# A change to a kernel

A Trainium2 kernel in raw Bass. Each change is traced through the code before it is run; then its result is given, and at the end why.

## The inputs

From the reference program:

~~~python
kernel_name = 'mk_gnn_resnorm_d2_gnn_r32_7e04f8'
~~~

The reference program's inputs, by name, type and shape:

~~~text
x: float32 [3125, 128]
src: int32 [53125]
dst: int32 [53125]
edge_attr_64: float32 [53125, 64]
L0_gnn_Wq: float32 [128, 128]
L0_gnn_bq: float32 [128]
L0_gnn_Wk: float32 [128, 128]
L0_gnn_bk: float32 [128]
L0_gnn_Wv: float32 [128, 128]
L0_gnn_bv: float32 [128]
L0_gnn_Wo: float32 [128, 128]
L0_gnn_bo: float32 [128]
L0_gnn_g1: float32 [128]
L0_gnn_b1: float32 [128]
L0_gnn_g2: float32 [128]
L0_gnn_b2: float32 [128]
L0_gnn_W1: float32 [128, 512]
L0_gnn_bf1: float32 [512]
L0_gnn_W2: float32 [512, 128]
L0_gnn_bf2: float32 [128]
L1_gnn_Wq: float32 [128, 128]
L1_gnn_bq: float32 [128]
L1_gnn_Wk: float32 [128, 128]
L1_gnn_bk: float32 [128]
L1_gnn_Wv: float32 [128, 128]
L1_gnn_bv: float32 [128]
L1_gnn_We: float32 [64, 128]
L1_gnn_Wskip: float32 [128, 128]
L1_gnn_bskip: float32 [128]
L1_gnn_g1: float32 [128]
L1_gnn_b1: float32 [128]
L1_gnn_g2: float32 [128]
L1_gnn_b2: float32 [128]
L1_gnn_Wf1: float32 [128, 512]
L1_gnn_bf1: float32 [512]
L1_gnn_Wf2: float32 [512, 128]
L1_gnn_bf2: float32 [128]
~~~

## The kernel

This version passes the check below. Parts that the changes do not touch are left out, as marked.

~~~python
from contextlib import ExitStack
import concourse.bass as bass
from concourse import mybir
F32 = mybir.dt.float32
BF16 = mybir.dt.bfloat16
I32 = mybir.dt.int32
U32 = mybir.dt.uint32
U8 = mybir.dt.uint8
ACT = mybir.ActivationFunctionType
ALU = mybir.AluOpType
AX = mybir.AxisListType
ENG = mybir.EngineType
ds = bass.ds
P = 128
N = 3125
E = 53125
D = 128
H = 8
C = D // H
FF = 512
ED = 64
NB = 26
NP = NB * P
J = 16
G = 26
T = J * G
EP = T * P
CH = G * P
TK = 4
TP = T // TK
BW = 10 * D
BIG = 3e38
START = 32
EPS = 1e-5
SLOTS = 3
ROW = 2 * (J + 1)
def build(nc, a, out):
# ... lines 38 to 43 stand in the diff
        def sb(name, shape, dt=F32):
            return ctx.enter_context(nc.sbuf_tensor(name, shape, dt))
        def sem(name):
            return ctx.enter_context(nc.semaphore(name))
        X = sb("X", [P, NP])
        Y = sb("Y", [P, NP])
        QT = sb("QT", [P, NP + P])
        AGG = sb("AGG", [P, NP + P])
        KV = sb("KV", [P, SLOTS, J, 2 * D])
        OHT = sb("OHT", [P, 2, 2, 8 * P])
# ... lines 54 to 60 stand in the diff
        GA = sb("GA", [P, SLOTS, P + 1], BF16)
        GF = sb("GF", [P, SLOTS, P], BF16)
        minus_big = sb("minus_big", [P, 1])
        idx = sb("idx", [P, SLOTS, J], U32)
        rel_edge = sb("rel_edge", [P, T])
        block_row = sb("block_row", [1, T], I32)
        first_row = sb("first_row", [1, T], I32)
# ... lines 68 to 73 left out
        dsel = sb("dsel", [P, J])
        ones = sb("ones", [1, P])
        ones3 = sb("ones3", [3, P], BF16)
        Wp = [sb("Wp0", [P, 3 * D]), sb("Wp1", [P, 4 * D])]
        BIAS = sb("BIAS", [3, BW], BF16)
        Bp = [BIAS[:, 0:3 * D], BIAS[:, 3 * D:7 * D]]
# ... lines 80 to 86 stand in the diff
        gb = sb("gb", [P, 4])
        GB = sb("GB", [P, 4, D])
        MEAN = sb("MEAN", [P, NB])
        RS = sb("RS", [P, NB])
# ... lines 91 to 104 left out
        gates = sb("gates", [P, ROW])
        max_row = sb("max_row", [P, ROW])
        mrow = sb("mrow", [P, ROW])
        max_before = sb("max_before", [P, 32])
        sum_rows = sb("sum_rows", [P, 2 * ROW])
        zrow = sb("zrow", [P, ROW])
        sum_before = sb("sum_before", [P, 32])
        RCD = sb("RCD", [P, J])
        RCS = sb("RCS", [P, SLOTS, J])
        PC = sb("PC", [P, 4])
        PS = [ctx.enter_context(nc.psum_tensor(f"PS{b}", [P, 512], F32)) for b in range(8)]
        xn = [TMP[:, k * D:(k + 1) * D] for k in range(2)]
        hN = [TMP[:, 256 + k * D:256 + (k + 1) * D] for k in range(2)]
        hT = [TMP[:, 512 + k * P:512 + (k + 1) * P] for k in range(2)]
        kv_out = [KV[:, 0, k, :] for k in range(4)]
        gT = [KV[:, 1, 2 * k:2 * k + 2, :].rearrange("p a (b n) -> p (a b) n", b=2) for k in range(2)]
        kv_flat = KV[:, :, :, :].rearrange("p s j d -> p (s j d)")
        pr_flat = PR[:, :, :].rearrange("p a n -> p (a n)")
# ... lines 123 to 130 stand in the diff
        dstC = prep[0:TP, 512:1026].bitcast(I32)
        srcC = prep[0:TP, 1026:1538].bitcast(I32)
        relC = prep[0:TP, 1538:1794].bitcast(BF16)
        blkC = prep[0:TP, 1794:1798].bitcast(I32)
        firstC, samerC, loopC, sameC = [prep[0:TP, 1798 + n * P:1798 + (n + 1) * P].bitcast(U8) for n in range(4)]
        countC = prep[0:TP, 2310:2822]
        passC = prep[0:TP, 2822:2826]
        seen_rows, pass_rows, own_seen = [prep[0:TP, 2832 + n * 420:2832 + n * 420 + T + 1] for n in range(3)]
# ... lines 139 to 148 stand in the diff
        gain_at_d = PS[6][:, P:P + J]
# ... lines 150 to 157 stand in the diff
            shift_made out_made out2_made bias_made bias_step warmed x_summed x_shifted x_out batch_step
            oht_ready oht2_step oht2_ready qe_ready prod_done e_ready e_used l_ready lt_ready
            fwd_done bwd_done max_turned carry_row max_kept max_back shift_done d_ready exp_ready
            gain_done weight_done sum_done total_done sums_turned zrow_done sums_kept sums_back zin_done z_done inv_done
            alpha_done rc_done rcd_done at_ready rce_ready rcs_ready oh_ready pv_ready agg_ready
            pc_ready act_col count_turned ga_ready
            """.split()
        S.update((n, sem(n)) for n in counts)
        def values(row, at, n, engine, most):
            return nc.values_load_multi_w_load_instructions(row[0:1, ds(at, n)], engines=(engine,), min_val=0, max_val=most,
# ... lines 168 to 189 left out
        def done(name, n):
            return S[name], n + START
        def rounds(f, eng):
            f(0, 0, soft=False, sums=False)
# ... lines 194 to 200 left out
            f(26, 26, logits=False, more=False)
            f(27, 27, logits=False, soft=False, more=False)
        kv_stored = [sem(f"kv_stored{k}") for k in range(4)]
# ... lines 204 to 209 stand in the diff
            def __init__(self, eng, name):
                self.eng, self.s, self.n = eng, S[name], 0
            def run(self, ins):
# ... lines 213 to 217 left out
        def _(sp):
# ... lines 219 to 228 left out
            sp.dma_start(prev_dst, a["dst_ends"][0]).then_inc(S["gates_in"], 16)
            sp.dma_start(last_dst, a["dst_ends"][1]).then_inc(S["gates_in"], 16)
            sp.dma_start(first_row[:, :], row(a["dst_first"])).then_inc(S["block_loaded"], 16)
            sp.wait_ge(*done("rel_made", 2))
            sp.dma_start(flat(rel_dram).rearrange("(p n) -> p n", p=TP), relC).then_inc(S["rel_stored"], 16)
            sp.dma_start(flat(block_dram).rearrange("(p n) -> p n", p=TP), blkC).then_inc(S["rel_stored"], 16)
            sp.wait_ge(*done("gate_made", 3))
            sp.dma_start(gate_dram, gate_rows).then_inc(S["gate_stored"], 16)
            sp.wait_ge(*done("loops_step", 13))
            for n, gate in enumerate((firstC, samerC, loopC, sameC)):
                sp.dma_start(bass.AP(edge_gates.tensor, n * CH, [[P, G], [TK * 4 * CH, J // TK], [4 * CH, TK], [1, P]]),
# ... lines 240 to 243 left out
            for h in range(H):
                sp.dma_start(GATES[h * J:(h + 1) * J, 0:4 * CH], edge_gates.rearrange("j a n -> j (a n)")).then_inc(S["edges_loaded"], 16)
            sp.wait_ge(S["gate_stored"], 16)
            for l in range(2):
                def store(n, k):
                    sp.wait_ge(*done("kv_copied", n + (l * NB + 1)))
                    sp.sem_inc(S["sp_go"], 1)
                    sp.dma_start(kv_table[ds(n * P, P), :], kv_out[k]).then_inc(kv_stored[k], 16)
                def stored(n, k):
                    sp.wait_ge(kv_stored[k], n * 4 + (16 - 4 * k + 16 * kv_uses[k] * l))
                    sp.sem_inc(S["kv_free"], 1)
                def indices(n, c, i=0):
# ... lines 256 to 258 left out
                    sp.sem_inc(S["sp_go"], 1)
                    sp.dma_start(idx[:, s, :], a["src_batch"][ds(n, 1), :, :].rearrange("a p j -> (a p) j")).then_inc(idx_loaded[s], 16)
                def places(n):
                    sp.wait_ge(*done("oht_ready", n * 2 + 2 * G * l))
                    sp.wait_ge(*done("oht2_ready", n * 2 + 2 * G * l))
                    sp.sem_inc(S["sp_go"], 1)
                    sp.dma_start(REL[:, :], rel_dram[ds(n, 1), :].broadcast_to([P, J * P])).then_inc(S["rel_loaded"], 16)
                def row_gates(n):
# ... lines 267 to 276 stand in the diff
                places(0)
                row_gates(0)
# ... lines 279 to 284 stand in the diff
                    if c + 3 < G:
# ... lines 286 to 303 stand in the diff
                    sp.wait_ge(*done("out_made", b1))
                else:
                    sp.wait_ge(*done("out2_made", (NB if b1 == full else b1) - DVE_OUT))
                sp.dma_start(out[b0 * P:b1 * P, :].rearrange("(b p) d -> p b d", p=P),
                             Y[:, b0 * P:b1 * P].rearrange("p (b d) -> p b d", b=b1 - b0)).then_inc(S["out_stored"], 16)
            sp.dma_start(out[full * P:N, :], Y[0:N - full * P, full * P:(full + 1) * P]).then_inc(S["out_stored"], 16)
            sp.wait_ge(S["out_stored"], 80)
# ... lines 311 to 316 stand in the diff
            g.memset(ident[:, :], 0.0).then_inc(S["consts_made"], 1)
            g.memset(hsel[:, :], 1.0).then_inc(S["consts_made"], 1)
            g.memset(max_row[:, :], 0.0).then_inc(S["consts_made"], 1)
            g.memset(sum_rows[:, :], 0.0).then_inc(S["consts_made"], 1)
            g.memset(SUG[:, :], 0.0).then_inc(S["consts_made"], 1)
            g.memset(QT[:, NP:NP + P], 0.0).then_inc(S["consts_made"], 1)
            g.memset(minus_big[:, :], -BIG).then_inc(S["consts_made"], 1)
            pool.wait_ge(*done("consts_made", 10))
            g.affine_select(out=ident[:, :], in_=ident[:, :], compare_op=ALU.not_equal, fill=1.0,
                            base=0, pattern=[[-1, P]], channel_multiplier=1).then_inc(S["consts_made"], 1)
            by_head = hsel[:, :].rearrange("p (h c) -> p h c", h=H)
            g.affine_select(out=by_head, in_=by_head, compare_op=ALU.is_ge, fill=0.0,
                            base=0, pattern=[[-C, H], [0, C]], channel_multiplier=1).then_inc(S["consts_made"], 1)
            g.iota(iota_row[:, :], pattern=[[1, P]], base=0, channel_multiplier=0,
                   allow_small_or_imprecise_dtypes=True).then_inc(S["consts_made"], 1)
            g.iota(minus_part[:, :], pattern=[[-P, 2]], base=0, channel_multiplier=-1,
                   allow_small_or_imprecise_dtypes=True).then_inc(S["consts_made"], 1)
            g.iota(iota_part[:, :], pattern=[[P, 2]], base=0, channel_multiplier=1,
                   allow_small_or_imprecise_dtypes=True).then_inc(S["consts_made"], 1)
            pool.wait_ge(*done("consts_made", 12))
            g.affine_select(out=by_head, in_=by_head, compare_op=ALU.is_ge, fill=0.0,
                            base=C - 1, pattern=[[C, H], [0, C]], channel_multiplier=-1).then_inc(S["consts_made"], 1)
            g.memset(own_tiles, 1.0).then_inc(S["gates_made"], 1)
            g.memset(SAME[:, CH:CH + 4], 0).then_inc(S["gates_made"], 1)
            by_tile = own_tiles.rearrange("p (q k) -> p q k", k=TK)
            pool.wait_ge(*done("gates_made", 1))
            g.affine_select(out=by_tile, in_=by_tile, compare_op=ALU.is_equal, fill=0.0,
                            base=0, pattern=[[-1, TP], [0, TK]], channel_multiplier=1).then_inc(S["gates_made"], 1)
            g.memset(AGG[:, :], 0.0).then_inc(S["gates_made"], 1)
            pool.wait_ge(S["weights_loaded"], 16 * WEIGHTS)
            for l in range(2):
                if l:
                    def keep(n, k):
                        pool.wait_ge(*done("xn_ready", n + (2 * NB + 1)))
                        pool.sem_inc(S["pool_go"], 1)
                        g.tensor_copy(X[:, ds(n * P, P)], xn[k]).then_inc(S["x_kept"], 1)
# ... lines 353 to 355 left out
                def gather(n, c, i=0):
                    s, u = c % SLOTS, i + (c // SLOTS + 1 + uses[c % SLOTS] * l)
                    pool.wait_ge(idx_loaded[s], u * 16)
                    for hh in range(2):
                        pool.wait_ge(*done("agg_ready", n * 4 + (4 * G * l + 2 * hh + 2 - 4 * SLOTS)))
                        pool.sem_inc(S["pool_go"], 1)
                        for j in range(hh * 8, hh * 8 + 8):
                            g.indirect_dma_start(KV[:, s, j, :], None, kv_table,
                                                 bass.IndirectOffsetOnAxis(ap=idx[:, s, j:j + 1], axis=0)).then_inc(gathered[s][hh], 16)
# ... lines 365 to 369 left out
                if l:
                    x3 = X[:, :].rearrange("p (n d) -> p n d", n=NB)
                    g.tensor_tensor(x3, x3, GB[:, 3, :].unsqueeze(1).broadcast_to([P, NB, D]), ALU.add).then_inc(S["x_shifted"], 1)
                if l == 0:
                    def sum_residuals(n, k):
                        pool.wait_ge(*done("res_ready", n + 1))
                        at = ds(n * P, P)
                        pool.sem_inc(S["pool_go"], 1)
                        g.tensor_tensor(X[:, at], X[:, at], Y[:, at], ALU.add).then_inc(S["x_summed"], 1)
                    blocks(pool, sum_residuals)
                else:
                    def affine(n, k):
                        at = ds(n * P, P)
                        pool.wait_ge(*done("xn_ready", n + (3 * NB + 1)))
                        pool.sem_inc(S["pool_go"], 1)
                        g.tensor_tensor(Y[:, at], Y[:, at], GB[:, 0, :], ALU.mult).then_inc(S["ln_affine"], 1)
                        pool.wait_ge(*done("ln_affine", n * 3 + 1))
                        pool.wait_ge(*done("tp_ready", n + (3 * NB - 1)))
                        pool.sem_inc(S["pool_go"], 1)
                        g.tensor_tensor(hN[k], Y[:, at], GB[:, 1, :], ALU.add).then_inc(S["ln_affine"], 1)
                        pool.wait_ge(*done("ln_affine", n * 3 + 2))
                        pool.sem_inc(S["pool_go"], 1)
                        g.tensor_tensor(Y[:, at], Y[:, at], GB[:, 1, :], ALU.add).then_inc(S["ln_affine"], 1)
# ... lines 393 to 399 left out
        def _(act):
# ... lines 401 to 408 left out
            def w(dst, src, name="weights_loaded"):
                act.dma_start(dst, src).then_inc(S[name], 16)
            row = lambda v: v.rearrange("(a n) -> a n", a=1)
            w(bias_raw[:, :], row(a["biases"]).broadcast_to([3, BW]), "first_weights")
            w(Wp[0][:, :], a["L0_qkv"], "first_weights")
# ... lines 414 to 420 stand in the diff
                w(bf1[l][:, :], a[f"L{l}_bf1"])
            w(GB[:, :, :].rearrange("p a d -> p (a d)"), row(a["L1_affine"]).broadcast_to([P, 4 * D]))
            act.wait_ge(*done("consts_made", 16))
            act.wait_ge(S["first_weights"], 16 * FIRST_WEIGHTS)
            for l in range(2):
                if l == 0:
                    roots(1)
                def turned(n, k):
                    act.wait_ge(*done("tp_ready", n + (2 * NB * l + 1)))
                    act.wait_ge(*done("proj_ready", n + (NB * l - 1)))
                    if l == 0:
                        sc.activation(hT[k % 2], PS[k % 2][:, 0:P], ACT.Identity, bias=gb[:, 1:2], scale=gb[:, 0:1]).then_inc(S["ht_ready"], 1)
                    else:
                        sc.activation(hT[k % 2], PS[k % 2][:, 0:P], ACT.Copy).then_inc(S["ht_ready"], 1)
                def keys_values(n, k):
                    act.wait_ge(*done("q_made", n + (NB * l + 1)))
                    act.wait_ge(*done("kv_free", n + (NB * l - 3)))
                    sc.activation(kv_out[k], PS[2 + k % 2][:, D:3 * D], ACT.Copy).then_inc(S["kv_copied"], 1)
                pipelined(act, (turned, 2), (keys_values, 0), slots=4)
                def one_hots(n):
                    act.wait_ge(S["rel_loaded"], n * 16 + (16 * G * l + 16))
# ... lines 442 to 448 left out
                def add_up(n, c, q):
                    if q % 2 == 0:
                        first[:] = values(first_row, n * J + 4 * q, 8, ENG.Activation, N)
                    act.wait_ge(*done("agg_ready", n * 4 + (4 * G * l + q + 1)))
                    bank = PS[4 + q % 2][:, :].rearrange("p (m n) -> p m n", m=4)
                    if q == 0:
                        act.wait_ge(*done("rcs_ready", n + (G * l + 1)))
                    act.wait_ge(*done("act_col", n * (2 * J) + (2 * T * l + 8 * q)))
                    sc.activation(PC[:, :], bank[:, :, 0], ACT.Copy).then_inc(S["pc_ready"], 1)
                    for m in range(4):
                        at, j = first[q % 2 * 4 + m], 4 * q + m
                        act.wait_ge(*done("act_col", n * (2 * J) + (2 * T * l + 2 * j - 1)))
                        sc.activation(AGG[:, ds(at + 1, P - 1)], bank[:, m, 1:P], ACT.Copy).then_inc(S["act_col"], 1)
                        act.wait_ge(*done("act_col", n * (2 * J) + (2 * T * l + 2 * j)))
                        if m == 0:
                            act.wait_ge(*done("pc_ready", n * 4 + (4 * G * l + q + 1)))
                        sc.activation(AGG[:, ds(at, 1)], AGG[:, ds(at, 1)], ACT.Identity, bias=PC[:, m:m + 1],
                                      scale=RCS[:, c % SLOTS, j:j + 1]).then_inc(S["act_col"], 1)
                def scale_at_d(n, c):
                    act.wait_ge(*done("rce_ready", n + (G * l + 1)))
                    act.wait_ge(*done("act_col", n * (2 * J) + (2 * T * l - 2 * J)))
# ... lines 470 to 473 left out
                def gates_of(n, c):
                    if l == 0 and c == 0:
                        act.wait_ge(S["edges_loaded"], 16 * H)
                    sc.activation(GA[:, c % SLOTS, :], SAME[:, ds(n * P, P + 1)], ACT.Identity, bias=minus_big[:, 0:1], scale=BIG)                        .then_inc(S["ga_ready"], 1)
                    sc.activation(GF[:, c % SLOTS, :], FIRST[:, ds(n * P, P)], ACT.Identity, bias=minus_big[:, 0:1], scale=BIG)                        .then_inc(S["ga_ready"], 1)
                def round(n, c, i=0, logits=True, soft=True, sums=True, more=True):
# ... lines 480 to 482 left out
                    if soft:
# ... lines 484 to 494 left out
                act.wait_ge(*done("rel_made", 3))
# ... lines 496 to 498 left out
                act.wait_ge(*done("gates_made", 4))
                rounds(round, act)
                roots(2 if l == 0 else 4)
                def gelus(n, k):
                    act.wait_ge(*done("hidden_ready", n + (NB * l + 1)))
                    act.wait_ge(*done("ffn_ready", n + (NB * l - 1)))
                    for c in range(4):
                        sc.activation(gT[k][:, c, :], PS[2 + k][:, c * P:(c + 1) * P], ACT.Gelu,
                                      bias=bf1[l][:, c:c + 1]).then_inc(S["gelu_ready"], 1)
                act.wait_ge(S["weights_loaded"], 16 * WEIGHTS)
# ... lines 509 to 516 left out
            def normalise_last(n, k):
                at, one = ds(n * P, P), ds(n, 1)
                sc.activation(Y[:, at], X[:, at], ACT.Identity, bias=SD[:, one], scale=RS[:, one]).then_inc(S["out2_made"], 1)
            blocks(act, normalise_last, first=DVE_OUT)
        @block.tensor
        def _(pe):
            te = nc.tensor
            for n in counts:
                pe.sem_inc(S[n], START)
            pe.wait_ge(*done("consts_made", 16))
            pe.wait_ge(*done("loops_step", 7))
            ends = tiles(countC)[:, :, P - 1]
            for k in range(TK):
                own = lambda x: x.rearrange("p (q k) -> p k q", k=TK)[:, k, :]
                te.matmul(own(count_rows), ends[:, k:k + 1].broadcast_to([TP, TP]), ident[0:TP, 0:TP], start=True, stop=True)
                last = te.matmul(own(same_rows), passC[:, k:k + 1].broadcast_to([TP, TP]), ident[0:TP, 0:TP], start=True, stop=True)
            last.then_inc(S["count_turned"], 1)
            pe.wait_ge(S["first_weights"], 16 * FIRST_WEIGHTS)
            pe.wait_ge(*done("bias_made", 1))
            for l in range(2):
                Wd = (3 + l) * D
                def turn(n, k):
                    pe.wait_ge(*done("xn_ready", n + (2 * NB * l + 1)))
                    pe.wait_ge(*done("ht_ready", n + (2 * NB * l - 1)))
                    te.transpose(PS[k][:, 0:P], xn[k], ident[:, :]).then_inc(S["tp_ready"], 1)
                def project(n, k):
                    pe.wait_ge(*done("ht_ready", n + (2 * NB * l + 1)))
                    pe.wait_ge(*done("kv_copied", n + (NB * l - 1)))
                    te.matmul(PS[2 + k][:, 0:Wd], ones3[:, :], Bp[l], start=True, stop=False)
                    te.matmul(PS[2 + k][:, 0:Wd], hT[k], Wp[l][:, :], start=False, stop=True).then_inc(S["proj_ready"], 1)
# ... lines 547 to 549 left out
                pe.wait_ge(*done("kv_copied", NB * (l + 1)))
                pe.wait_ge(S["weights_loaded"], 16 * WEIGHTS)
                blks = [None] * 8
                def queries_of(n, q):
                    if q % 2 == 0:
                        blks[:] = values(block_row, n * J + 4 * q, 8, ENG.PE, NP - P)
                        pe.wait_ge(*done("oht2_ready" if q // 2 else "oht_ready", n * 2 + (2 * G * l + 2)))
                    pe.wait_ge(*done("prod_done", n * 4 + (4 * G * l + q - 1)))
                    for m in range(4):
                        blk = blks[q % 2 * 4 + m]
                        o = PS[q % 2][:, m * P:(m + 1) * P]
                        e0 = ((4 * q + m) % 8) * P
                        te.matmul(o, OHT[:, q // 2, 0, e0:e0 + P], QT[:, ds(blk, P)], start=True, stop=False)
                        last = te.matmul(o, OHT[:, q // 2, 1, e0:e0 + P], QT[:, ds(blk + P, P)], start=False, stop=True)
                    last.then_inc(S["qe_ready"], 1)
                def edge_part(n, q):
# ... lines 566 to 574 stand in the diff
                    pe.wait_ge(*done("rcs_ready", n + G * l))
                    te.transpose(logits_t, Ls[:, :], ident[:, :]).then_inc(S["lt_ready"], 1)
                def turn_alpha(n):
                    pe.wait_ge(*done("alpha_done", n + (G * l + 1)))
                    te.transpose(alpha_t, AL[:, :], ident[:, :]).then_inc(S["at_ready"], 1)
                def spread_gains(n):
# ... lines 581 to 588 stand in the diff
                        j = 4 * q + m
                        last = te.matmul(PS[4 + q % 2][:, m * P:(m + 1) * P], KV[:, c % SLOTS, j, D:2 * D],
                                         OH[:, j * P:(j + 1) * P], start=True, stop=True)
                    last.then_inc(S["agg_ready"], 1)
                def round(n, c, i=0, logits=True, soft=True, sums=True, more=True):
# ... lines 594 to 611 left out
                    if soft:
# ... lines 613 to 629 left out
                for n in range(NB):
                    k = n % 2
                    pe.wait_ge(*done("res_ready", n + (NB * l - 1)))
                    if l == 0:
                        te.matmul(PS[k][:, 0:P], ones3[:, :], bo, start=True, stop=False)
                        te.matmul(PS[k][:, 0:P], AGG[:, n * P:(n + 1) * P], Wo[:, :], start=False, stop=True).then_inc(S["att_ready"], 1)
                    else:
                        te.transpose(PS[k][:, 0:P], AGG[:, n * P:(n + 1) * P], ident[:, :]).then_inc(S["att_ready"], 1)
                pe.wait_ge(*done("res_ready", NB * (l + 1)))
                def turn2(n, k):
# ... lines 640 to 644 left out
                    te.transpose(PS[k][:, 0:P], (hN if l else xn)[k], ident[:, :]).then_inc(S["tp_ready"], 1)
                def widen(n, k):
                    pe.wait_ge(*done("ht_ready", n + ((2 * l + 1) * NB + 1)))
                    pe.wait_ge(*done("gelu_ready", n * 4 + (4 * NB * l - 4)))
                    for c in range(4):
                        last = te.matmul(PS[2 + k][:, c * P:(c + 1) * P], W1[l][:, c * P:(c + 1) * P], hT[k], start=True, stop=True)
                    last.then_inc(S["hidden_ready"], 1)
                def narrow(n, k):
# ... lines 653 to 656 left out
                    for c in range(4):
                        last = te.matmul(o, gT[k][:, c, :], W2[l][:, c, :], start=False, stop=(c == 3))
                    last.then_inc(S["ffn_ready"], 1)
# ... lines 660 to 662 left out
        def _(dve):
# ... lines 664 to 666 left out
            def block_stats(src, n):
                v.bn_stats(BN[:, ds(n, 1), :].rearrange("p a c -> p (a c)"), src[:, ds(n * P, P)]).then_inc(S["stat_step"], 1)
            def inv_std(n):
# ... lines 670 to 677 left out
                v.tensor_scalar(RS[:, :], RS[:, :], 1.0 / D, EPS, ALU.mult, ALU.add).then_inc(S["moment_step"], 1)
# ... lines 679 to 681 left out
                dve.sem_inc(S["var_ready"], 1)
# ... lines 683 to 689 left out
            v.tensor_scalar(blkC, edge_dst[:, :, 0], 7, 7, ALU.logical_shift_right, ALU.logical_shift_left).then_inc(S["rel_made"], 1)
            v.tensor_tensor(tiles(sameC), edge_dst, before_edge, ALU.is_equal).then_inc(S["loops_step"], 1)
            v.tensor_tensor(tiles(loopC), edge_dst, tiles(srcC), ALU.is_equal).then_inc(S["loops_step"], 1)
            v.tensor_tensor(tiles(firstC), edge_dst, before_edge[:, :, 0:1].broadcast_to([TP, TK, P]), ALU.is_equal).then_inc(S["loops_step"], 1)
            v.tensor_tensor(passC, edge_dst[:, :, P - 1], before_edge[:, :, 0], ALU.is_equal).then_inc(S["loops_step"], 1)
            dve.wait_ge(*done("rel_made", 1))
            v.tensor_tensor(tiles(relC), edge_dst, blkC.unsqueeze(2).broadcast_to([TP, TK, P]), ALU.subtract).then_inc(S["rel_made"], 1)
            dve.wait_ge(*done("loops_step", 4))
            v.memset(tiles(sameC)[:, :, 0:1], 0).then_inc(S["loops_step"], 1)
            v.memset(tiles(samerC)[:, :, 0:1], 0).then_inc(S["loops_step"], 1)
            dve.wait_ge(*done("loops_step", 5))
            scan(countC, sameC, loopC, 0.0, ALU.mult, ALU.add).then_inc(S["loops_step"], 1)
            v.tensor_copy(tiles(samerC)[:, :, 1:P], tiles(sameC)[:, :, 1:P][:, :, ::-1]).then_inc(S["loops_step"], 1)
            dve.wait_ge(S["dste_loaded"], 32)
            v.tensor_tensor(rel_edge[:, :], dst_edge, dst_first[:, :], ALU.subtract).then_inc(S["rel_made"], 1)
            dve.wait_ge(S["gates_in"], 32)
            v.memset(gate_rows, -BIG).then_inc(S["gate_made"], 1)
            v.tensor_tensor(same_tile, last_dst, prev_dst, ALU.is_equal).then_inc(S["gate_made"], 1)
            dve.wait_ge(*done("gate_made", 2))
            v.tensor_scalar(slots(gate_rows)[:, :, 1:J + 1], same_tile.unsqueeze(1).broadcast_to([G, 2, J]), 1.0, BIG,
                            ALU.subtract, ALU.mult).then_inc(S["gate_made"], 1)
            bias = Steps(dve, "bias_step")
            def split_biases(first, end):
# ... lines 713 to 722 left out
                dve.sem_inc(S["bias_made"], 1)
            dve.wait_ge(S["first_weights"], 16 * FIRST_WEIGHTS)
            dve.wait_ge(*done("consts_made", 16))
            v.tensor_reduce(dsel[:, :], ident[:, :].rearrange("p (h j) -> p j h", h=H), AX.X, ALU.add).then_inc(S["prep_step"], 1)
            split_biases(0, 3)
            dve.wait_ge(*done("count_turned", 1))
            dve.wait_ge(*done("gates_made", 3))
            v.memset(seen_rows[:, 0:1], 0.0).then_inc(S["loops_step"], 1)
            v.tensor_copy(pass_rows[:, 0:T], same_rows).then_inc(S["loops_step"], 1)
            dve.wait_ge(*done("loops_step", 10))
            scan(seen_rows[:, 1:T + 1], pass_rows[:, 0:T], count_rows, 0.0, ALU.mult, ALU.add).then_inc(S["loops_step"], 1)
            dve.wait_ge(*done("loops_step", 11))
            v.tensor_tensor(own_seen[:, 0:T], seen_rows[:, 0:T], own_tiles, ALU.mult).then_inc(S["seen_step"], 1)
            dve.wait_ge(*done("seen_step", 1))
            v.tensor_reduce(seenC, own_seen[:, 0:T].rearrange("p (q k) -> p k q", k=TK), AX.X, ALU.add).then_inc(S["seen_step"], 1)
            v.scalar_tensor_tensor(loopC, countC, 1.0, loopC, ALU.is_equal, ALU.mult).then_inc(S["loops_step"], 1)
            dve.wait_ge(*done("loops_step", 12))
            dve.wait_ge(*done("seen_step", 2))
            v.tensor_tensor(tiles(countC), tiles(firstC), seenC.unsqueeze(2).broadcast_to([TP, TK, P]), ALU.mult).then_inc(S["seen_step"], 1)
            dve.wait_ge(*done("seen_step", 3))
            v.tensor_tensor(loopC, loopC, countC, ALU.is_gt).then_inc(S["loops_step"], 1)
# ... lines 744 to 748 left out
            for l in range(2):
# ... lines 750 to 754 left out
                def queries(n, k):
                    at = ds(n * P, P)
                    dve.wait_ge(*done("proj_ready", n + (NB * l + 1)))
                    if l:
                        dve.wait_ge(*done("x_kept", n + 1))
                        v.tensor_tensor(Y[:, at], PS[2 + k][:, 3 * D:4 * D], X[:, at], ALU.add).then_inc(S["batch_step"], 1)
                    v.tensor_scalar(QT[:, at], PS[2 + k][:, 0:D], 0.25, None, ALU.mult).then_inc(S["q_made"], 1)
                def one_hots1(n):
                    dve.wait_ge(S["rel_loaded"], n * 16 + (16 * G * l + 16))
# ... lines 764 to 776 left out
                def products(n, c, q):
# ... lines 778 to 781 left out
                    v.tensor_tensor(PR[:, q % 2, :].rearrange("p (j d) -> p j d", j=4), KV[:, c % SLOTS, 4 * q:4 * q + 4, 0:D],
                                    PS[q % 2][:, :].rearrange("p (j d) -> p j d", j=4), ALU.mult).then_inc(S["prod_done"], 1)
# ... lines 784 to 797 left out
                by_slot = lambda x: slots(x)[:, :, 1:J + 1]
                earlier = lambda x: slots(x)[:, :, 0:J]
# ... lines 800 to 803 left out
                def carry_max(n):
                    dve.wait_ge(S["gate_loaded"], n * 16 + (16 * G * l + 16))
                    dve.wait_ge(*done("max_turned", n + (G * l + 1)))
                    scan(mrow[:, :], gates[:, :], max_row[:, :], 0.0, ALU.add, ALU.max).then_inc(S["carry_row"], 1)
                def max_back(n):
                    dve.wait_ge(*done("carry_row", n + (G * l + 1)))
                    v.transpose(max_before[:, :], earlier(mrow[:, :])).then_inc(S["max_back"], 1)
                    v.tensor_copy(slots(max_row[:, :])[:, :, 0], slots(mrow[:, :])[:, :, J]).then_inc(S["max_kept"], 1)
# ... lines 812 to 819 left out
                def segment_sums(n):
# ... lines 821 to 823 left out
                    v.tensor_tensor(gain, PT[:, P:P + 1], FIRST[:, ds(n * P + (P - 1), 1)], ALU.mult).then_inc(S["gain_done"], 1)
# ... lines 825 to 835 left out
                def carry_sum(n):
                    dve.wait_ge(*done("sums_turned", n + (G * l + 1)))
                    scan(zrow[:, :], sum_rows[:, ROW:2 * ROW], sum_rows[:, 0:ROW], 0.0, ALU.mult, ALU.add).then_inc(S["zrow_done"], 1)
                def sums_back(n):
                    dve.wait_ge(*done("zrow_done", n + (G * l + 1)))
                    v.transpose(sum_before[:, :], earlier(zrow[:, :])).then_inc(S["sums_back"], 1)
                    v.tensor_copy(slots(sum_rows[:, 0:ROW])[:, :, 0], slots(zrow[:, :])[:, :, J]).then_inc(S["sums_kept"], 1)
                def alphas(n):
# ... lines 844 to 850 left out
                    dve.wait_ge(*done("inv_done", n + (G * l + 1)))
                    v.tensor_tensor(AL[:, :], p_of[:, 0:P], ZB[:, :], ALU.mult).then_inc(S["alpha_done"], 1)
                    v.scalar_tensor_tensor(cols[:, 3:4], FIRST[:, ds(n * P, 1)], cols[:, 2:3], ZB[:, 0:1], ALU.mult, ALU.mult).then_inc(S["rc_done"], 1)
                def gains(n):
# ... lines 855 to 863 stand in the diff
                                    ALU.is_equal).then_inc(S["oh_ready"], 1)
                def weigh(n, c, q):
                    if q == 0:
                        dve.wait_ge(*done("at_ready", n + (G * l + 1)))
                    v4 = KV[:, c % SLOTS, 4 * q:4 * q + 4, D:2 * D].rearrange("p m (h c) -> p m h c", h=H)
                    at = alpha_t.rearrange("p (h j) -> p j h", h=H)[:, 4 * q:4 * q + 4, :].unsqueeze(3).broadcast_to([P, 4, H, C])
                    v.tensor_tensor(v4, v4, at, ALU.mult).then_inc(S["pv_ready"], 1)
                def round(n, c, i=0, logits=True, soft=True, sums=True, more=True):
                    if logits:
                        add_edges(n, c, i, 0)
                    if soft:
# ... lines 875 to 877 left out
                    if soft:
# ... lines 879 to 884 left out
                    if soft:
# ... lines 886 to 888 left out
                    if soft:
# ... lines 890 to 897 left out
                    if soft:
                        segment_sums(n - 1)
                    next(places, None)
                    if soft:
                        turn_sums(n - 1)
                        totals(n - 1)
                    if logits:
                        add_products(n, 2)
                    if soft:
                        carry_sum(n - 1)
                    if logits:
                        add_edges(n, c, i, 3)
# ... lines 910 to 919 stand in the diff
                        for q in range(4):
                            weigh(n - 1, c - 1, q)
                pipelined(dve, (normal, 3), (queries, 0))
                if l:
# ... lines 924 to 931 left out
                def residual(n, k):
                    at = ds(n * P, P)
                    dve.wait_ge(*done("att_ready", n + (NB * l + 1)))
                    v.tensor_tensor(Y[:, at], PS[k][:, 0:P], (Y if l else X)[:, at], ALU.add).then_inc(S["res_ready"], 1)
                def residual_stats(n, k):
                    dve.wait_ge(*done("res_ready", n + (NB * l + 1)))
                    block_stats(Y, n)
                pipelined(dve, (residual, 1), (residual_stats, 0))
                inv_std(2 if l == 0 else 4)
                def normal2(n, k):
                    if l == 0:
                        dve.wait_ge(*done("tp_ready", n + (NB - 1)))
                        normalise(xn[k], Y, n).then_inc(S["xn_ready"], 1)
                    else:
                        normalise(Y[:, ds(n * P, P)], Y, n).then_inc(S["xn_ready"], 1)
                def turned2(n, k):
                    dve.wait_ge(*done("tp_ready", n + ((2 * l + 1) * NB + 1)))
                    dve.wait_ge(*done("hidden_ready", n + (NB * l - 1)))
                    if l == 0:
                        v.tensor_scalar(hT[k], PS[k][:, 0:P], gb[:, 2:3], gb[:, 3:4], ALU.mult, ALU.add).then_inc(S["ht_ready"], 1)
                    else:
                        v.tensor_copy(hT[k], PS[k][:, 0:P]).then_inc(S["ht_ready"], 1)
                def add_ffn(n, k):
                    at = ds(n * P, P)
                    dve.wait_ge(*done("ffn_ready", n + (NB * l + 1)))
                    if l == 0:
                        dve.wait_ge(*done("x_summed", n + 1))
                        v.tensor_tensor(X[:, at], PS[4 + k][:, 0:P], X[:, at], ALU.add).then_inc(S["ffn_added"], 1)
                    else:
                        dve.wait_ge(*done("ln_affine", n * 3 + 3))
                        v.tensor_tensor(Y[:, at], PS[4 + k][:, 0:P], Y[:, at], ALU.add).then_inc(S["ffn_added"], 1)
                def ffn_stats(n, k):
                    dve.wait_ge(*done("ffn_added", n + (NB * l + 1)))
                    block_stats(Y if l else X, n)
# ... lines 966 to 968 left out
            def normal3(n, k):
                dve.wait_ge(*done("ln_last", n - 1))
                normalise(xn[k], Y, n).then_inc(S["xn_ready"], 1)
            def add_input(n, k):
                at = ds(n * P, P)
# ... lines 974 to 978 left out
            pipelined(dve, (normal3, 3), (add_input, 1), (out_stats, 0))
            inv_std(6)
            v.scalar_tensor_tensor(SD[:, :], MEAN[:, :], -1.0, RS[:, :], ALU.mult, ALU.mult).then_inc(S["shift_made"], 1)
# ... lines 982 to 988 stand in the diff
_AFFINE = ("g1", "b1", "g2", "b2")
def kernel(**inputs):
    import numpy as np
# ... lines 992 to 994 left out
    src = np.zeros(EP, np.int32)
    src[:E] = inputs["src"]
    dst = np.full(EP + 2, N, np.int32)
# ... lines 998 to 1000 left out
    x = np.zeros((NP, D), np.float32)
    x[:N] = inputs["x"]
    edges = np.zeros((EP, ED), np.float32)
    edges[:E] = inputs["edge_attr_64"]
    arrays = {
        "x": x,
        "src": src,
        "dst": dst,
        "src_batch": np.ascontiguousarray(src.reshape(G, J, P).transpose(0, 2, 1)),
# ... lines 1010 to 1016 stand in the diff
    arrays["biases"] = np.concatenate([inputs[name] for name in _BIASES])
    arrays["L0_qkv"] = np.concatenate([inputs[f"L0_gnn_W{n}"] for n in ("q", "k", "v")], axis=1)
    arrays["L1_qkvs"] = np.concatenate([inputs[f"L1_gnn_W{n}"] for n in ("q", "k", "v", "skip")], axis=1)
    arrays["L0_affine"] = np.ascontiguousarray(np.stack([inputs[f"L0_gnn_{n}"] for n in _AFFINE], axis=1))
    arrays["L1_affine"] = np.concatenate([inputs[f"L1_gnn_{n}"] for n in _AFFINE])
    for l in range(2):
        arrays[f"L{l}_bf1"] = np.ascontiguousarray(np.reshape(inputs[f"L{l}_gnn_bf1"], (FF // P, P)).T)
    a = {}
    for name, v in arrays.items():
        dt = U32 if name == "src_batch" else mybir.dt.from_np(v.dtype)
        a[name] = nc.dram_tensor(f"in_{name}", v.shape, dt, kind="ExternalInput").ap()
    out = nc.dram_tensor("out_0", (N, D), F32, kind="ExternalOutput").ap()
# ... lines 1029 to 1031 left out
~~~

## The check

Each version is built for the chip and then run in the instruction-level simulator with its race detector on. The run must end, and the outputs must be finite and agree with the reference within bounds. A version can fail by a data race, a semaphore race, a deadlock, NaN or inf, wrong values, a read of memory that it has not written, or a refusal by the build. The simulator fills memory that was never written with NaN and refuses most reads of bytes that still belong to an earlier tile.

## Change 1, to the kernel above

~~~diff
--- before.py
+++ after.py
@@ -38,6 +38,7 @@
     kv_table = nc.dram_tensor("kv_table", (NP, 2 * D), F32, kind="Internal").ap()
     rel_dram = nc.dram_tensor("rel_dram", (G, J * P), BF16, kind="Internal").ap()
     block_dram = nc.dram_tensor("block_dram", (G, J), I32, kind="Internal").ap()
+    window_dram = nc.dram_tensor("window_dram", (G, P, J * P), F32, kind="Internal").ap()
     gate_dram = nc.dram_tensor("gate_dram", (G, ROW), F32, kind="Internal").ap()
     edge_gates = nc.dram_tensor("edge_gates", (J, 4, CH), U8, kind="Internal").ap()
     with ExitStack() as ctx:
@@ -54,7 +55,7 @@
         OH = sb("OH", [P, J * P])
         REL = sb("REL", [P, J * P], BF16)
         PR = sb("PR", [P, 2, 512])
-        EA = sb("EA", [ED, J * P])
+        EA = sb("EA", [2 * ED, J // 2 * P])
         GATES = sb("GATES", [P, 4 * CH + 4], U8)
         FIRST, SAMER, LOOP1 = [GATES[:, n * CH:(n + 1) * CH] for n in range(3)]
         SAME = GATES[:, 3 * CH:4 * CH + 4]
@@ -80,7 +81,7 @@
         bo = BIAS[:, 7 * D:8 * D]
         bf2 = [BIAS[:, (8 + l) * D:(9 + l) * D] for l in range(2)]
         Wo = sb("Wo", [P, D])
-        We = sb("We", [ED, D])
+        We = sb("We", [2 * ED, 2 * D])
         W1 = [sb(f"W1{l}", [P, FF]) for l in range(2)]
         W2 = [sb(f"W2{l}", [P, 4, D]) for l in range(2)]
         bf1 = [sb(f"bf1{l}", [P, 4]) for l in range(2)]
@@ -123,8 +124,8 @@
         bias_raw = OH[0:3, 0:BW]
         bias_hi = pr_flat[0:3, 0:448].bitcast(BF16)
         bias_mid = pr_flat[0:3, 448:896].bitcast(BF16)
-        bias_lo = EA[0:3, 0:448].bitcast(BF16)
-        bias_rest = EA[0:3, 448:448 + 896]
+        bias_lo = Y[0:3, 512:960].bitcast(BF16)
+        bias_rest = Y[0:3, 960:960 + 896]
         dst_edge = OHT[:, 1, 1, 0:T].bitcast(I32)
         prep = kv_flat[:, 2 * J * 2 * D:3 * J * 2 * D]
         dst_first = prep[:, 0:T].bitcast(I32)
@@ -139,10 +140,10 @@
         seenC = prep[0:TP, 4092:4096]
         own_tiles = Y[0:TP, 0:T]
         count_rows, same_rows = PS[4][0:TP, 0:T], PS[5][0:TP, 0:T]
-        last_dst = EA[0:G, 1344:1360].bitcast(I32)
-        prev_dst = EA[0:G, 1360:1376].bitcast(I32)
-        same_tile = EA[0:G, 1376:1392]
-        gate_rows = EA[0:G, 1392:1392 + ROW]
+        last_dst = Y[0:G, 1900:1916].bitcast(I32)
+        prev_dst = Y[0:G, 1916:1932].bitcast(I32)
+        same_tile = Y[0:G, 1932:1948]
+        gate_rows = Y[0:G, 1948:1948 + ROW]
         tiles = lambda x: x.rearrange("p (k e) -> p k e", k=TK)
         slots = lambda x: x.rearrange("p (h j) -> p h j", j=J + 1)
         max_col, sum_col = max_before[:, 31:32], sum_before[:, 31:32]
@@ -150,8 +151,8 @@
         logits_t, alpha_t = PS[6][:, 0:P], PS[7][:, 0:P]
         S = {n: sem(n) for n in """x_loaded x2_loaded dst_loaded dste_loaded gates_in first_weights weights_loaded
             rel_stored block_loaded gate_stored edges_stored edges_loaded
-            rel_loaded gate_loaded out_stored""".split()}
-        counts = """consts_made rel_made gate_made prep_step kv_copied kv_free gates_made loops_step seen_step
+            rel_loaded gate_loaded windows_stored out_stored""".split()}
+        counts = """we_zeroed consts_made rel_made gate_made prep_step kv_copied kv_free gates_made loops_step seen_step
             pool_go sp_go stat_step moment_step var_ready sd_ready rs_ready
             xn_ready tp_ready ht_ready proj_ready q_made x_kept
             ln_affine ln_last att_ready res_ready hidden_ready gelu_ready ffn_ready ffn_added
@@ -204,6 +205,7 @@
         kv_uses = [len(range(k, NB, 4)) for k in range(4)]
         uses = [len(range(s, G, SLOTS)) for s in range(SLOTS)]
         idx_loaded = [sem(f"idx_loaded{s}") for s in range(SLOTS)]
+        windows_loaded = [sem(f"windows_loaded{hh}") for hh in range(2)]
         ea_loaded = [sem(f"ea_loaded{hh}") for hh in range(2)]
         gathered = [[sem(f"gathered{s}{hh}") for hh in range(2)] for s in range(SLOTS)]
         class Steps:
@@ -267,10 +269,19 @@
                     sp.wait_ge(*done("carry_row", n + G * l))
                     sp.sem_inc(S["sp_go"], 1)
                     sp.dma_start(gates[:, :], gate_dram[ds(n, 1), :].broadcast_to([P, ROW])).then_inc(S["gate_loaded"], 16)
+                def store_windows(n):
+                    sp.wait_ge(*done("oh_ready", n * 2 + 2))
+                    sp.sem_inc(S["sp_go"], 1)
+                    sp.dma_start(window_dram[ds(n, 1), :, :].rearrange("a p n -> (a p) n"), OH[:, :]).then_inc(S["windows_stored"], 16)
+                def load_windows(n, hh):
+                    c = slice(hh * 8 * P, (hh + 1) * 8 * P)
+                    sp.wait_ge(*done("agg_ready", n * 4 + (4 * G - 2 + 2 * hh)))
+                    sp.sem_inc(S["sp_go"], 1)
+                    sp.dma_start(OH[:, c], window_dram[ds(n, 1), :, c].rearrange("a p n -> (a p) n")).then_inc(windows_loaded[hh], 16)
                 def features(n, hh):
                     sp.wait_ge(*done("e_ready", n * 4 + (2 * hh - 2)))
                     sp.sem_inc(S["sp_go"], 1)
-                    sp.dma_start(EA[:, hh * 8 * P:(hh + 1) * 8 * P], a["edge_batch"][ds(n, 1), :, hh * 8 * P:(hh + 1) * 8 * P]
+                    sp.dma_start(EA[:, hh * 4 * P:(hh + 1) * 4 * P], a["edge_batch"][ds(n, 1), :, hh * 4 * P:(hh + 1) * 4 * P]
                                  .rearrange("a p j -> (a p) j")).then_inc(ea_loaded[hh], 16)
                 for n in range(SLOTS):
                     indices(n, n)
@@ -279,6 +290,7 @@
                 if l:
                     features(0, 0)
                     features(0, 1)
+                    sp.wait_ge(S["windows_stored"], 16 * G)
                 pipelined(sp, (store, 2), (stored, 0), slots=4)
                 places(1)
                 def round(n, c, i=0):
@@ -286,18 +298,29 @@
                         indices(n + 3, c + 3, i)
                     if l and c + 1 < G:
                         features(n + 1, 0)
+                    if l and c:
+                        load_windows(n - 1, 0)
                     if c:
                         row_gates(n)
+                    if l and c:
+                        load_windows(n - 1, 1)
                     if l and c + 1 < G:
                         features(n + 1, 1)
                     if c + 2 < G:
                         places(n + 2)
+                    if l == 0 and c:
+                        store_windows(n - 1)
                 round(0, 0)
                 with sp.Fori(0, 7) as i:
                     for k in range(3):
                         round(i * 3 + (1 + k), 1 + k, i)
                 for n in range(22, G):
                     round(n, n)
+                if l == 0:
+                    store_windows(G - 1)
+                else:
+                    load_windows(G - 1, 0)
+                    load_windows(G - 1, 1)
             full = N // P
             for b0, b1 in ((0, DVE_OUT // 2), (DVE_OUT, (DVE_OUT + full) // 2), (DVE_OUT // 2, DVE_OUT), ((DVE_OUT + full) // 2, full)):
                 if b1 <= DVE_OUT:
@@ -311,6 +334,7 @@
         @block.gpsimd
         def _(pool):
             g = nc.gpsimd
+            g.memset(We[:, :], 0.0).then_inc(S["we_zeroed"], 1)
             g.memset(ones[:, :], 1.0).then_inc(S["consts_made"], 1)
             g.memset(ones3[:, :], 1.0).then_inc(S["consts_made"], 1)
             g.memset(one_col[:, :], 1.0).then_inc(S["consts_made"], 1)
@@ -414,7 +438,9 @@
             w(gb[:, :], a["L0_affine"], "first_weights")
             w(Wp[1][:, :], a["L1_qkvs"])
             w(Wo[:, :], a["L0_gnn_Wo"])
-            w(We[:, :], a["L1_gnn_We"])
+            act.wait_ge(*done("we_zeroed", 1))
+            for b in range(2):
+                w(We[b * ED:(b + 1) * ED, b * D:(b + 1) * D], a["L1_gnn_We"])
             for l, f in ((0, ""), (1, "f")):
                 w(W1[l][:, :], a[f"L{l}_gnn_W{f}1"])
                 w(W2[l][:, :, :], a[f"L{l}_gnn_W{f}2"].rearrange("(c k) n -> k c n", k=P))
@@ -566,9 +592,9 @@
                     if q % 2 == 0:
                         pe.wait_ge(ea_loaded[q // 2], n * 16 + 16)
                     pe.wait_ge(*done("e_used", n * 4 + (q - 1)))
-                    for m in range(4):
-                        e0 = (4 * q + m) * P
-                        last = te.matmul(PS[2 + q % 2][:, m * P:(m + 1) * P], EA[:, e0:e0 + P], We[:, :], start=True, stop=True)
+                    for m in range(2):
+                        e0 = (2 * q + m) * P
+                        last = te.matmul(PS[2 + q % 2][:, 2 * m * D:2 * (m + 1) * D], EA[:, e0:e0 + P], We[:, :], start=True, stop=True)
                     last.then_inc(S["e_ready"], 1)
                 def turn_logits(n):
                     pe.wait_ge(*done("l_ready", n * 4 + (4 * G * l + 4)))
@@ -581,8 +607,10 @@
                     pe.wait_ge(*done("rcd_done", n + (G * l + 1)))
                     te.matmul(gain_at_d, hsel[:, :], RCD[:, :], start=True, stop=True).then_inc(S["rce_ready"], 1)
                 def add_up(n, c, q):
-                    if q == 0:
-                        pe.wait_ge(*done("oh_ready", n * 2 + (2 * G * l + 2)))
+                    if q == 0 and l == 0:
+                        pe.wait_ge(*done("oh_ready", n * 2 + 2))
+                    if q % 2 == 0 and l:
+                        pe.wait_ge(windows_loaded[q // 2], n * 16 + 16)
                     pe.wait_ge(*done("pv_ready", n * 4 + (4 * G * l + q + 1)))
                     pe.wait_ge(*done("act_col", n * (2 * J) + (2 * T * l + 8 * (q - 1))))
                     for m in range(4):
@@ -855,9 +883,11 @@
                     dve.wait_ge(*done("rc_done", n + (G * l + 1)))
                     dve.wait_ge(*done("rce_ready", n + G * l))
                     v.tensor_scalar(RCD[:, :], dsel[:, :], cols[:, 3:4], None, ALU.mult).then_inc(S["rcd_done"], 1)
-                def windows(n, hh):
+                def windows(n, c, hh):
                     if hh == 0:
-                        dve.wait_ge(*done("agg_ready", n * 4 + 4 * G * l))
+                        dve.wait_ge(*done("agg_ready", n * 4))
+                    if hh == 0 and c:
+                        dve.wait_ge(S["windows_stored"], n * 16)
                     v.tensor_tensor(OH[:, hh * 8 * P:(hh + 1) * 8 * P].rearrange("p (m n) -> p m n", m=8),
                                     iota_row[:, :].unsqueeze(1).broadcast_to([P, 8, P]),
                                     rel_edge[:, ds(n * J + 8 * hh, 8)].unsqueeze(2).broadcast_to([P, 8, P]),
@@ -910,10 +940,13 @@
                         products(n, c, 3)
                     if soft:
                         sums_back(n - 1)
-                        windows(n - 1, 0)
+                    if soft and l == 0:
+                        windows(n - 1, c - 1, 0)
+                    if soft:
                         alphas(n - 1)
                         gains(n - 1)
-                        windows(n - 1, 1)
+                    if soft and l == 0:
+                        windows(n - 1, c - 1, 1)
                     if logits:
                         add_products(n, 3)
                     if soft:
@@ -982,7 +1015,7 @@
             blocks(dve, lambda n, k: normalise(Y[:, ds(n * P, P)], X, n).then_inc(S["out_made"], 1), end=DVE_OUT)
 DVE_OUT = 14
 FIRST_WEIGHTS = 3
-WEIGHTS = 10
+WEIGHTS = 11
 _SHAPED = ["L0_gnn_Wo", "L0_gnn_W1", "L0_gnn_W2", "L1_gnn_We", "L1_gnn_Wf1", "L1_gnn_Wf2"]
 _BIASES = ["L0_gnn_bq", "L0_gnn_bk", "L0_gnn_bv", "L1_gnn_bq", "L1_gnn_bk", "L1_gnn_bv", "L1_gnn_bskip", "L0_gnn_bo",
            "L0_gnn_bf2", "L1_gnn_bf2"]
@@ -1010,7 +1043,7 @@
         "dst_edge": np.ascontiguousarray(dst[1:EP + 1].reshape(T, P).T),
         "dst_ends": np.stack([dst[0:EP:P].reshape(G, J), dst[P:EP + 1:P].reshape(G, J)]),
         "dst_first": np.ascontiguousarray(dst[1:EP + 1].reshape(T, P)[:, 0]),
-        "edge_batch": np.ascontiguousarray(edges.reshape(G, J * P, ED).transpose(0, 2, 1)),
+        "edge_batch": np.ascontiguousarray(edges.reshape(G, J // 2, 2, P, ED).transpose(0, 2, 4, 1, 3)).reshape(G, 2 * ED, J // 2 * P),
     }
     for name in _SHAPED:
         arrays[name] = np.ascontiguousarray(inputs[name])
~~~

### Trace

1. Hunks in order.
- `window_dram` (G, P, J*P) F32 is added.
- `EA` goes from [64, 2048] to [128, 1024].
- `We` goes from [64, 128] to [128, 256].
- `bias_lo`, `bias_rest`, `last_dst`, `prev_dst`, `same_tile` and `gate_rows` move from `EA` to `Y`.
- Semaphores `windows_stored`, `we_zeroed` and two `windows_loaded` are new.
- SP gains `store_windows` (layer 0), `load_windows` (layer 1), a wait for 16*G and tail calls; `features` halves its columns.
- Pool zeroes `We`; ACT waits, then loads two blocks; `WEIGHTS` becomes 11.
- PE `edge_part` runs two N=256 matmuls, banks PS[2] and PS[3]; `add_up` waits differ by layer.
- DVE `windows` takes `c` and runs only in layer 0.
- `edge_batch` is repacked.

2. Is the repacked edge product right? `reshape(G, J // 2, 2, P, ED).transpose(0, 2, 4, 1, 3)` gives row b*64+d and column t*128+p for edge tile 2t+b. `We` is block diagonal, block b at rows b*64 and columns b*128. The matmul yields [128 edges, 256], with tile 2t in the left half and 2t+1 in the right. For q=0, m=1: e0=128, t=1, output columns 256..511, tiles 2 and 3. For q=3, m=1: t=7, tiles 14 and 15. That is the old layout of tile 4q+m at m*128. Output is one bank. Each matmul has `start=True` on its own columns; the Trainium skill's PSUM page says the flag clears bits and not data, so the first half survives. Values agree.

3. `features` and its wait: hh=0 writes columns 0..511, t 0..3, used by q=0,1; hh=1 writes 512..1023, used by q=2,3. The wait `n * 4 + (2 * hh - 2)` is, for n=1, 2 and 4: exactly the quarters that read each half. All 128 rows of `EA` are written by the DMA before `ea_loaded` is met, so no unwritten row enters the K=128 contraction.

4. Are the off-diagonal blocks of `We` zero, and not zeroed after the load? Pool's memset increments `we_zeroed`; `act.wait_ge(*done("we_zeroed", 1))` asks for 33, which needs PE's 32 and the memset's 1. `we_zeroed` is in `counts`, so PE adds START. Neither side waits for ACT. Weight DMAs: Wp1, Wo, We twice, W1, W2, bf1 twice each, GB: 11, equal to `WEIGHTS`. PE waits for 16*11 before the rounds. Ordered.

5. The aliases in `Y` (3328 columns): own_tiles 0..415, bias_lo 512..959, bias_rest 960..1855, last_dst 1900..1915, prev_dst 1916..1931, same_tile 1932..1947, gate_rows 1948..1981. Disjoint. Printed early writers of `Y` write only through these aliases. The first later writer is `residual` in layer 0, behind `att_ready`. Could that overtake the `gate_dram` store? SP waits `gate_stored` 16 before its layer loop, and every round needs SP's loads, so the store is complete. For the biases, `bias_raw` in `OH` and `bias_hi` in `PR` would be destroyed by the rounds, so the split must end earlier than the residual. The second call itself is left out.

6. Layer-0 writing of `OH`. Tile 0: `windows(0, 0, 0)` waits agg_ready 0 and nothing more; no store exists. Tile 1: waits agg_ready 4 and windows_stored 16. Tile 12: 48 and 192. Tile 25: 100 and 400. Store n is issued only after `oh_ready` 2n+2, which itself follows the wait for 16n, so only n stores can have incremented at that point. A sum of partial completions cannot meet the wait early.

7. Does `if hh == 0 and c` drop the wait inside the dynamic loop? It does so only where c-1 is 0, which is round c=1. The body of `rounds` is left out, but `f(27, 27, logits=False, soft=False, more=False)` shows that sums trail by two, so round 1 must differ from steady rounds in `sums`, and a repeated body would have c of 2 or more. On SP, the loop has c=1..3, and `l == 0 and c` holds on every trip: stores 0..20 there, 21..24 after it, 25 in the tail. Total 26.

8. Layer-0 deadlock? SP round n issues row_gates(n) and places(n+2), then waits for `oh_ready` 2n, from DVE round n. DVE round n needs gates n-1 (SP round n-1 or the first call), one-hots from rel n+1 (SP round n-1) and store n-2 (SP round n-1). That last store waits for `oh_ready` 2(n-1), from DVE round n-1. Each dependence goes to an earlier round, or to an earlier item. The chain ends at round 0, where nothing is stored. The tail store 25 needs `oh_ready` 52, made in DVE round 26, which needs nothing later from SP.

9. Layer-1 reads of DRAM and writes of `OH`. `sp.wait_ge(S["windows_stored"], 16 * G)` asks for 416, all 26 stores landed, before any load; the skill's DMA page makes the full count the proof of landing. First load: tile 0, hh=0 waits agg_ready 102, so tile 25's q=0 and 1 have read j 0..7, columns 0..1023. hh=1 waits 104. Tile 12: 150 and 152. Tile 25: 202 and 204, the layer-1 counts of tile 24. Halves match PE's columns: q=0,1 read j 0..7.

10. PE waits for `windows_loaded[q // 2]` at n*16+16 for q=0 and q=2: 16 for tile 0, 208 for tile 12, 416 for tile 25. Each half has its own semaphore, and the next load on it is issued only after the matmuls that passed the previous wait. No second DMA can fill the count. `oh_ready` is not needed again: PE asks for it only where `l == 0`.

11. Layer-1 circular wait? SP round n waits on tile n-2's sums, which belong to PE round n, and depend on DVE's `weigh` of round n-1 and on loads of SP round n-1. Behind those waits stand row_gates(n), features(n+1, 1) and places(n+2), first wanted in round n+1. `features(n + 1, 0)`, the one that an early edge product would need, precedes the loads. PE's order inside a round is left out; only fetching q=2 of tile n+1 before the sums of tile n-2 could close a cycle, and the `features(n+1, 1)` wait for all of tile n speaks against it.

12. What went with DVE's removed layer-1 wait on `agg_ready`? It guarded `OH`, now guarded by SP. `AL` is rewritten by `alphas` after `weigh` of the tile before had waited for `at_ready`, so PE's read is over. `KV` slots are protected by Pool's own `agg_ready` waits; `RCD` by `rce_ready`. PS[4] and PS[5] are evacuated by ACT alone in the rounds.

13. Space and shapes: `EA` shrinks by 4096 bytes per partition, `We` grows by 512. The new window DMAs merge a size-1 dim with the 128 partitions and keep long contiguous rows. About 116 semaphores are listed, below the 256 on the core, of which some are reserved.

14. Weighing: no printed line yields a fault. The riskiest access is the load into `OH` over PE's and the store's reads, closed by `agg_ready` per half and the wait for 416. What remains open is the unseen round order and second bias split. The forecast is a pass.

Verdict before the run: it passes the check (chance of passing: 86 in 100).

### Result

The version passed the check. It also gave the right result on a Trainium2 chip.

## Why change 1 passed

A near version read memory that it had not written, or went out of bounds:

~~~text
RuntimeError: Attempt to read data for sbuf tensor zrow (id: 66) accessed memory that's uninitialized
~~~

From that version to this one (the hunks that bear on the fault; 11 others are left out):

~~~diff
--- before.py
+++ after.py
@@ -936,4 +939,5 @@
                         add_edges(n, c, i, 3)
                         products(n, c, 3)
+                    if soft:
                         sums_back(n - 1)
                     if soft and l == 0:
~~~

The most breakable place is the soft block of DVE's `round`, which the change cuts up so that only `windows` depends on `l == 0`. `sums_back(n - 1)` must stay under `if soft:`. The first trip is `f(0, 0, soft=False, sums=False)`: logits run, but no tile is behind them.

The near version lacked that `if soft:`, so `sums_back(n - 1)` fell under the preceding `if logits:` and ran in round 0 with n - 1 = -1. Its wait `done("zrow_done", n + (G * l + 1))` then asks for START + 0 = 32, which PE's opening increments alone meet. No `carry_sum` had written `zrow`, and the message names exactly that tensor. Likely the reader was the `v.transpose` of `earlier(zrow[:, :])`, the first of the two reads. The same nesting would also skip `sums_back` in `f(26, 26, logits=False, more=False)`; not run.

The rule comes from the check and the message: a version can fail by a read of bytes never written. The code decides it, since a wait for a count of zero orders nothing.

The rest holds by `sp.wait_ge(S["windows_stored"], 16 * G)`, 416, before any window load, and by `load_windows` waiting for `agg_ready` per half. The paired edge product stands on `we_zeroed` and eleven weight loads.

The trace in hindsight. The forecast was right. Steps 9 and 10 decided it: waits of 102 and 104 for tile 0, 202 and 204 for tile 25, and a count of 416 for the 26 stores landed, all recounting correctly. One place was missed: no step examined the split `if soft:` block around `sums_back`, where the near version failed. Step 11 rested on PE's left-out order inside a round, step 5 on the left-out second bias split, and step 7 inferred the left-out loop body of `rounds`. The pass settles that these bring no failure in the check; the chip run also gave the right result.

To carry over. When a guarded block is split so that one call gets an extra condition, recheck which guard each remaining call falls under and run the first trip: with counters preset by `START`, a wait for tile -1 passes at once.
